# A change to a kernel

A Trainium2 kernel in raw Bass. Each change is traced through the code before it is run; then its result is given, and at the end why.

## The inputs

The reference program's inputs, by name, type and shape:

~~~text
x: float32 [16, 128, 256]
ctx_1024: float32 [16, 128, 256]
mask_SxS2_fk0: float32 [128, 128]
mask_BxS2_bf0: bool [16, 128]
L0_attn_W_in: float32 [256, 512]
L0_attn_conv_w: float32 [256, 1, 3]
L0_attn_W_B: float32 [256, 16]
L0_attn_W_C: float32 [256, 16]
L0_attn_W_delta: float32 [256, 256]
L0_attn_delta_base: float32 [256]
L0_attn_W_tau: float32 [256, 256]
L0_attn_A_log: float32 [256, 16]
L0_attn_W_out: float32 [256, 256]
L0_xattn_Wq: float32 [256, 256]
L0_xattn_bq: float32 [256]
L0_xattn_Wk: float32 [256, 256]
L0_xattn_bk: float32 [256]
L0_xattn_Wv: float32 [256, 256]
L0_xattn_bv: float32 [256]
L0_xattn_Wo: float32 [256, 256]
L0_xattn_bo: float32 [256]
L0_ffn_gate_w: float32 [256, 4]
L0_ffn_gate_b: float32 [4]
L0_ffn_sw1: float32 [2, 256, 1024]
L0_ffn_sb1: float32 [2, 1024]
L0_ffn_sw2: float32 [2, 1024, 256]
L0_ffn_sb2: float32 [2, 256]
L0_ffn_rw1: float32 [4, 256, 1024]
L0_ffn_rb1: float32 [4, 1024]
L0_ffn_rw2: float32 [4, 1024, 256]
L0_ffn_rb2: float32 [4, 256]
L1_attn_Wq: float32 [256, 512]
L1_attn_Wkv: float32 [256, 1024]
L1_attn_Wo: float32 [512, 256]
L1_xattn_W_q: float32 [256, 256]
L1_xattn_b_q: float32 [256]
L1_xattn_W_k: float32 [256, 256]
L1_xattn_b_k: float32 [256]
L1_xattn_W_v: float32 [256, 256]
L1_xattn_b_v: float32 [256]
L1_xattn_W_o: float32 [256, 256]
L1_xattn_b_o: float32 [256]
L1_ffn_Wr: float32 [8, 256]
L1_ffn_br: float32 [8]
L1_ffn_W1: float32 [8, 1024, 256]
L1_ffn_b1: float32 [8, 1024]
L1_ffn_W2: float32 [8, 256, 1024]
L1_ffn_b2: float32 [8, 256]
L1_ffn_gamma: float32 [256]
L1_ffn_beta: float32 [256]
~~~

## The kernel

This version passes the check below. Parts that the changes do not touch are left out, as marked.

~~~python
from contextlib import ExitStack
import numpy as np
import concourse.bass as bass
from concourse import mybir
ALU = mybir.AluOpType
ACT = mybir.ActivationFunctionType
AX = mybir.AxisListType
# ... lines 8 to 13 stand in the diff
KT = DM // P
GB = 4
GROUPS = TILES // GB
GT = GB * SEQ
LN_EPS = 1e-5
class Chain:
    def __init__(self, engine, sem):
        self.engine, self.sem = engine, sem
        self.done, self.base, self.inside = 0, 0, None
    def link(self, instruction):
        instruction.then_inc(self.sem, 1)
        self.done += 1
        self.engine.wait_ge(self.sem, self.base + self.done)
    def enter(self, turn, links):
        self.before, self.links = self.done, links
        self.base, self.done = turn * links + self.before, 0
    def leave(self, turns):
        assert self.done == self.links, (self.done, self.links)
        self.base, self.done = 0, self.before + turns * self.links
class Core:
    def __init__(self, nc, ctx):
        self.nc, self.ctx = nc, ctx
    def sem(self, name):
        return self.ctx.enter_context(self.nc.semaphore(name))
    def stage_sems(self, prefix, names):
        return {n: self.nc.alloc_semaphore(prefix + n) for n in names.split()}
    def retire(self, sems):
        nc, handles = self.nc, list(sems.values())
        numbers = sorted(h.num for h in handles)
        with nc.Block() as block:
            @block.sync
            def _(sp):
                at = 0
                while at < len(numbers):
                    end = at
                    while end + 1 < len(numbers) and numbers[end + 1] == numbers[end] + 1:
                        end += 1
                    sp.sem_clear(range(numbers[at], numbers[end] + 1))
                    at = end + 1
        for h in handles:
            nc.release_semaphore(h)
    def keep(self, name, shape, dt=F32):
        return self.ctx.enter_context(self.nc.sbuf_tensor(name, shape, dt))
def product(nc, out, lhs, rhs, first, last, skip=False):
    (lh, ll), (rh, rl) = lhs, rhs
    nc.tensor.matmul(out, lh, rl, start=first, stop=False, skip_group_check=skip)
    nc.tensor.matmul(out, ll, rh, start=False, stop=False, skip_group_check=skip)
    return nc.tensor.matmul(out, lh, rh, start=False, stop=last, skip_group_check=skip)
def variance(core, dve, chain, variance_ready, tiles=slice(0, TILES)):
# ... lines 63 to 70 left out
    nc.vector.scalar_tensor_tensor(out=var, in0=diff, scalar=0.25, in1=var,
                                   op0=ALU.mult, op1=ALU.add).then_inc(variance_ready, 1)
def inverse_deviation(core, pool, variance_ready, scale_ready, parts=((0, GB), (GB, TILES)), count=1):
    pool.wait_ge(variance_ready, count)
    for start, end in parts:
        core.nc.gpsimd.tensor_tensor(core.ln[:, 3, start:end], core.ln[:, 1, start:end],
                                     core.minus_half[:, start:end], ALU.pow).then_inc(scale_ready, 1)
def split_low(core, dve, raw, split, w_high, w_low):
    for i, (whole, (high, low)) in enumerate(zip(raw, split)):
        dve.wait_ge(w_high, i + 1)
        core.nc.vector.tensor_tensor(low[:], whole, high[:].bitcast(F32), ALU.subtract).then_inc(w_low, 1)
# ... lines 82 to 87 stand in the diff
    ident_set = core.sem("ident_set")
    with nc.Block() as block:
        @block.sync
        def _(sp):
            sp.dma_start(core.x[:], w["x"]).then_inc(x_in, 16)
# ... lines 93 to 98 stand in the diff
                                    fill=1.0, base=0, pattern=[[-1, P]], channel_multiplier=1)
        @block.vector
        def _(dve):
            dve.wait_ge(x_in, 16)
            for t in range(TILES):
                nc.vector.bn_stats(st[:, t, :], core.x[:, t, :])
def state_space(core, w):
    nc, x, ident = core.nc, core.x, core.ident
    STATE = w["A_log"].shape[2]
    PAIRS = STATE // 2
    PAD = SEQ + 2
    EPS_DA = 1e-6
    LEAST_A = -1e16
    with ExitStack() as ctx:
        def sb(name, shape, dt=F32):
            return ctx.enter_context(nc.sbuf_tensor("m_" + name, shape, dt))
        def ps(name, shape):
            return ctx.enter_context(nc.psum_tensor("m_" + name, shape, F32))
# ... lines 117 to 121 left out
        raw = [w_in, w_bc, w_delta, w_tau, w_out]
# ... lines 123 to 132 left out
        xnt = (sb("xnt_hi", [P, KT, GT], F32R), sb("xnt_lo", [P, KT, GT], F32R))
# ... lines 134 to 139 left out
        gate = sb("gate", [P, KT, GT])
# ... lines 141 to 162 left out
        s = core.stage_sems("m_", names)
        FRONT = 3
        def run(engine, front, slot, close, chain=None, links=0):
# ... lines 166 to 487 left out
                def layer_norm(g):
                    for t in range(GB):
                        last = nc.vector.tensor_scalar(xn[:, t, :], x[:, bass.ds(g * GB + t, 1), :].squeeze(1),
                                                       core.ln[:, 0, bass.ds(g * GB + t, 1)],
                                                       core.ln[:, 3, bass.ds(g * GB + t, 1)],
                                                       ALU.subtract, ALU.mult)
                    last.then_inc(s["xn_ready"], 1)
# ... lines 495 to 514 left out
                dve.sem_inc(s["x_updated"], 1)
# ... lines 516 to 674 left out
def cross_attention(core, w, name, masked):
    nc, x, ident = core.nc, core.x, core.ident
    HEADS, HD = 16, DM // 16
# ... lines 678 to 681 left out
    SLOTS = BATCH * ROWS
    UB = 2
    UT, US, UNITS = UB * SEQ, UB * ROWS, BATCH // UB
    TURN, USE, SCALE, HEADS_TURN, PROJECT, ADD = 2, 3, 7, 8, 9, 11
    BODY = 2 * US
    HEAD = ADD
    LOOPS = (SLOTS - HEAD) // BODY
    with ExitStack() as ctx:
        def sb(n, shape, dt=F32):
            return ctx.enter_context(nc.sbuf_tensor(f"{name}_{n}", shape, dt))
        def ps(n):
            return ctx.enter_context(nc.psum_tensor(f"{name}_{n}", [P, GT], F32))
        raw = [sb(n, [P, KT, DM]) for n in ("w_q", "w_k", "w_v", "w_o")]
# ... lines 695 to 705 left out
            keep = sb("keep", [P, TILES, SEQ])
        xn = sb("xn", [P, UB, DM])
        xnt = (sb("xnt_hi", [P, KT, UT], F32R), sb("xnt_lo", [P, KT, UT], F32R))
# ... lines 709 to 718 left out
        mixed = sb("mixed", [P, DM])
# ... lines 720 to 727 left out
        s = core.stage_sems(name + "_", names)
        LOADS = 9 + 2 * masked
        taken = s["scores_taken"] if masked else s["shift_ready"]
        def run(engine, front, step, chain=None, links=0):
# ... lines 732 to 793 left out
                pe.sem_inc(s["out_ready"], 1)
# ... lines 795 to 962 left out
                dve.sem_inc(s["x_updated"], 1)
                def layer_norm(t):
                    for b in range(UB):
                        last = nc.vector.tensor_scalar(xn[:, b, :], x[:, bass.ds(t * UB + b, 1), :].squeeze(1),
                                                       core.ln[:, 0, bass.ds(t * UB + b, 1)],
                                                       core.ln[:, 3, bass.ds(t * UB + b, 1)],
                                                       ALU.subtract, ALU.mult)
                    last.then_inc(s["xn_ready"], 1)
# ... lines 971 to 1058 left out
                        nc.vector.tensor_tensor(xb, xb, ps_p[:, DM:2 * DM], ALU.add).then_inc(s["x_updated"], 1)
# ... lines 1060 to 1070 left out
def experts(core, w, name, shared, routed, softmax_first, out=None):
    nc, x, ident = core.nc, core.x, core.ident
    final = out is not None
    E, PAIRS = shared + routed, (shared + routed) // 2
    FF = w[f"{name}_W1"].shape[3]
    FT = FF // P
    STEPS = 2 * GROUPS * FT
    UP, HID, RING = 3, 3, 4
    LAG = 3
    TOP = 2
    with ExitStack() as ctx:
        def sb(n, shape, dt=F32):
            return ctx.enter_context(nc.sbuf_tensor(f"{name}_{n}", shape, dt))
        def ps(n):
            return ctx.enter_context(nc.psum_tensor(f"{name}_{n}", [P, GT], F32))
        w_r, w_r_hi, w_r_lo = (sb(f"w_r{i}", [P, KT, P], F32R if i else F32) for i in range(3))
        logits_t = sb("logits_t", [routed, TILES * SEQ])
        b_r, b_1, b_2 = sb("b_r", [P, routed]), sb("b_1", [P, E, FT]), sb("b_2", [P, E, DM])
        before = sb("before", [P, routed, routed])
        raw = sb("raw_1", [P, KT, FF]), sb("raw_2", [P, FT, DM])
        w_1 = [(sb(f"w1_hi{j}", [P, KT, FF], F32R), sb(f"w1_lo{j}", [P, KT, FF], F32R)) for j in range(2)]
        w_2 = [(sb(f"w2_hi{j}", [P, FT, DM], F32R), sb(f"w2_lo{j}", [P, FT, DM], F32R)) for j in range(2)]
        zero = sb("zero", [P, 1, 1])
        b_now = sb("b_now", [P, 2, FT])
        xnt = (sb("xnt_hi", [P, KT, TILES * SEQ], F32R), sb("xnt_lo", [P, KT, TILES * SEQ], F32R))
        y = sb("y", [P, TILES, DM]) if final else x
        normal = [y[:, g * GB:(g + 1) * GB, :] for g in range(GROUPS)] if final else \
            [sb(f"xn{g}", [P, GB, DM]) for g in range(2)] * 2
        hid = sb("hid", [P, HID, GT])
        hid_hi, hid_lo = sb("hid_hi", [P, RING, GT], F32R), sb("hid_lo", [P, RING, GT], F32R)
        gates = sb("gates", [P, TILES, E])
        score, excess = sb("score", [P, TILES, routed]), sb("excess", [P, TILES, routed])
        rank, best = sb("rank", [P, TILES, routed]), sb("best", [P, TILES])
        above, equal = (sb(n, [P, TILES, routed, routed]) for n in ("above", "equal"))
        if final:
            gamma, beta = sb("gamma", [P, DM]), sb("beta", [P, DM])
        ps_u = [ps(f"u{i}") for i in range(UP)]
        ps_a = [[ps(f"a{i}{j}") for j in range(2)] for i in range(2)]
        ps_r = ps("r")
        ps_x = [ps_u[0:2], ps_a[0]] * 2
# ... lines 1111 to 1113 left out
        s = core.stage_sems(name + "_", names)
        SMALL = 5 + 2 * final
        def group_of(step):
            return step // (GROUPS * FT), step // FT % GROUPS, step % FT
        with nc.Block() as block:
# ... lines 1119 to 1137 left out
                pool.sem_inc(s["w_split"], 2)
# ... lines 1139 to 1143 left out
                nc.gpsimd.tensor_copy(w_r_hi[:], w_r[:]).then_inc(s["router_ready"], 1)
# ... lines 1145 to 1169 left out
                pe.sem_inc(s["down_done"], RING + GROUPS * FT)
# ... lines 1171 to 1180 left out
                def route(g):
                    pe.wait_ge(s["xn_low"], KT * g + KT)
                    if g >= 2:
                        pe.wait_ge(s["logits_copied"], g - 1)
                    for k in range(KT):
                        last = product(nc, ps_a[1][g % 2][:], [a[:, k, :] for a in (w_r_hi, w_r_lo)],
                                       [a[:, k, g * GT:(g + 1) * GT] for a in xnt], k == 0, k == KT - 1)
                    last.then_inc(s["logits_turned"], 1)
                def turn_back(g):
                    pe.wait_ge(s["logits_copied"], g + 1)
                    for t in range(GB * g, GB * g + GB):
                        last = nc.tensor.transpose(ps_r[:, t * routed:(t + 1) * routed],
                                                   logits_t[:, t * P:(t + 1) * P], ident[0:routed, 0:routed])
                    return last
# ... lines 1195 to 1231 left out
                def copy_logits(g):
                    ac.wait_ge(s["logits_turned"], g + 1)
                    nc.scalar.activation(logits_t[:, g * GT:(g + 1) * GT], ps_a[1][g % 2][0:routed, :],
                                         ACT.Copy).then_inc(s["logits_copied"], 1)
# ... lines 1236 to 1246 left out
                ac.sem_inc(s["hid_ready"], UP)
                ac.sem_inc(s["hid_high"], HID)
# ... lines 1249 to 1267 left out
            def _(dve):
# ... lines 1269 to 1272 left out
                def layer_norm(g):
                    if not final and g >= 2:
                        dve.wait_ge(s["xn_turned"], KT * (g - 1))
                    for t in range(GB):
                        last = normalise(core, normal[g][:, t, :], GB * g + t)
                    last.then_inc(s["xn_ready"], 1)
# ... lines 1279 to 1318 left out
                dve.sem_inc(s["hid_low"], HID)
                dve.sem_inc(s["acc_taken"], 2)
                FIRST_ACC = FT - 1 + LAG + 1
                BIAS_LEAD = 4
                def two_experts(e2, finish):
                    for n in range(STEPS - FT + FIRST_ACC + 1):
                        if n < STEPS:
                            dve.wait_ge(s["hid_high"], HID + e2 * STEPS + n + 1)
                            nc.vector.tensor_tensor(hid_lo[:, n % RING, :], hid[:, n % HID, :],
                                                    hid_hi[:, n % RING, :].bitcast(F32),
                                                    ALU.subtract).then_inc(s["hid_low"], 1)
                        r, late = divmod(n + BIAS_LEAD - FIRST_ACC, FT)
# ... lines 1331 to 1338 left out
                        r, late = divmod(n - FIRST_ACC, FT)
                        if late == 0 and 0 <= r < STEPS // FT:
                            q = e2 * (STEPS // FT) + r
                            j, g, _ = group_of(r * FT)
                            dve.wait_ge(s["down_done"], RING + GROUPS * FT + FT * q + FT)
                            for t in range(GB):
                                yt = y[:, g * GB + t, :]
# ... lines 1346 to 1353 left out
                        r, late = divmod(n - 5 - FIRST_ACC, FT)
# ... lines 1355 to 1362 left out
                def normalise_result(g):
                    dve.wait_ge(s["scale2_ready"], g + 1)
                    dve.wait_ge(s["beta_added"], 1)
# ... lines 1366 to 1370 left out
                    for t in range(g * GB, (g + 1) * GB):
                        last = nc.vector.scalar_tensor_tensor(out=x[:, t, :], in0=y[:, t, :],
                                                              scalar=core.ln[:, 3, t:t + 1], in1=x[:, t, :],
                                                              op0=ALU.mult, op1=ALU.add)
                    last.then_inc(s["x_updated"], 1)
                with dve.Fori(0, PAIRS - 1) as e2:
                    chain.enter(e2, STEPS // FT)
                    two_experts(e2, False)
                    chain.leave(PAIRS - 1)
                two_experts(PAIRS - 1, True)
                if final:
# ... lines 1382 to 1387 stand in the diff
    INNER = HEADS * HD
    SIDES = P // HD
    JT = INNER // P
    VW = HD + 1
    SCALE = 16.0
    LEAST_NORM, LEAST_SUM = 1e-12, 1e-6
    RING = 4
    with ExitStack() as ctx:
        def sb(n, shape, dt=F32):
            return ctx.enter_context(nc.sbuf_tensor(f"a_{n}", shape, dt))
        def ps(n):
            return ctx.enter_context(nc.psum_tensor(f"a_ps_{n}", [P, GT], F32))
        raw = [sb("w_q", [P, KT, INNER]), sb("w_kv", [P, KT, 2 * INNER]), sb("w_o", [P, JT, DM])]
# ... lines 1401 to 1405 left out
        xnt = (sb("xnt_hi", [P, KT, SEQ], F32R), sb("xnt_lo", [P, KT, SEQ], F32R))
# ... lines 1407 to 1413 left out
        mixed = sb("mixed", [P, INNER])
# ... lines 1415 to 1417 left out
        ps_x = ps("x")
# ... lines 1419 to 1423 left out
        s = core.stage_sems("a_", names)
        FIRST, PEELED, LAST = -2, 1, TILES + 1
        LOOPS = (TILES - 4) // RING
        def turns(engine, step, chain=None, links=0):
# ... lines 1428 to 1431 left out
            with engine.Fori(0, LOOPS) as g:
                if chain:
                    chain.enter(g, RING * links)
                for i in range(RING):
                    step(g * RING + PEELED + i, (PEELED + i) % RING, lambda n: True)
                if chain:
                    chain.leave(LOOPS)
            for t in range(PEELED + LOOPS * RING, LAST):
                plain(t)
        with nc.Block() as block:
            @block.sync
# ... lines 1443 to 1448 stand in the diff
                nc.gpsimd.memset(less_scale[:], -SCALE)
                nc.gpsimd.memset(minus_half[:], -0.5).then_inc(s["consts_set"], 1)
                inverse_deviation(core, pool, s["variance_ready"], s["scale_ready"])
                pool.wait_ge(s["consts_set"], 1)
                def step(t, at, on):
# ... lines 1454 to 1464 left out
            def _(pe):
                pe.wait_ge(s["consts_set"], 1)
                def step(t, at, on):
# ... lines 1468 to 1488 left out
                    if on(2):
                        pe.wait_ge(s["xn_ready"], t + 3)
                        if on(-1):
                            pe.wait_ge(s["x_updated"], t)
# ... lines 1493 to 1495 left out
                        last.then_inc(s["xn_turned"], 1)
                    if on(0):
                        pe.wait_ge(s["qt_ready"], t + 1)
                        pe.wait_ge(s["kt_ready"], t + 1)
                        for o in range(SIDES):
                            part = slice(o * HD, (o + 1) * HD)
# ... lines 1502 to 1505 left out
                    if on(2):
                        pe.wait_ge(s["xn_low"], t + 3)
                    if on(-1):
# ... lines 1509 to 1513 left out
                        last.then_inc(s["out_ready"], 1)
# ... lines 1515 to 1565 left out
            def _(dve):
# ... lines 1567 to 1573 left out
                def layer_norm(j, at):
                    nc.vector.tensor_scalar(xn[:, at % RING, :], entry(x, j), core.ln[:, 0, bass.ds(j, 1)],
                                            core.ln[:, 3, bass.ds(j, 1)], ALU.subtract,
                                            ALU.mult).then_inc(s["xn_ready"], 1)
# ... lines 1578 to 1580 left out
                dve.sem_inc(s["x_updated"], 1)
                def step(t, at, on):
# ... lines 1583 to 1606 left out
                        nc.vector.tensor_tensor(xb, xb, ps_x[:, DM:2 * DM], ALU.add).then_inc(s["x_updated"], 1)
                        dve.wait_ge(s["x_updated"], t + 1)
                        nc.vector.bn_stats(entry(core.stats, t - 1), xb)
                    if on(1):
                        dve.wait_ge(s["norm_ready"], t + 2)
                        qk_at = qk[:, (at + 1) % RING].rearrange("p a (h d) -> p (a h) d", d=HD)
                        nc.vector.tensor_tensor(qk_at, qk_at, norm[:, (at + 1) % RING].unsqueeze(2)
                                                .to_broadcast([P, 2 * HEADS, HD]), ALU.mult).then_inc(s["unit_ready"], 1)
# ... lines 1615 to 1635 left out
def rows(a):
# ... lines 1637 to 1640 left out
    at = {f"{name}_W{c}": (f"{prefix}_W{underscore}{c}", turned) for c in "qkvo"}
# ... lines 1642 to 1647 left out
LAYOUT = {
# ... lines 1649 to 1674 left out
    "e1_W1": ("L1_ffn_W1", lambda a: stacked(a.swapaxes(1, 2))),
    "e1_b1": ("L1_ffn_b1", lambda a: a.reshape(len(a), -1, P).transpose(2, 0, 1)),
    "e1_W2": ("L1_ffn_W2", lambda a: stacked(a.swapaxes(1, 2))),
    "e1_b2": ("L1_ffn_b2", as_is),
    "e1_gamma": ("L1_ffn_gamma", as_is),
    "e1_beta": ("L1_ffn_beta", as_is),
# ... lines 1681 to 1686 stand in the diff
def decoder(nc, w, out):
    with ExitStack() as ctx:
        core = Core(nc, ctx)
        core.x = core.keep("x_stream", [P, TILES, DM])
        core.stats = core.keep("stats", [P, TILES, 6])
# ... lines 1692 to 1704 stand in the diff
    nc = bacc.Bacc("TRN2", target_bir_lowering=False, num_devices=1)
    arrays, w = {}, {}
    for name, (source, lay) in LAYOUT.items():
        sources = (source,) if isinstance(source, str) else source
        arrays[name] = lay(*(np.asarray(inputs[n]) for n in sources))
    arrays = {"in_" + n: np.ascontiguousarray(a) for n, a in (arrays | constants()).items()}
# ... lines 1711 to 1716 left out
~~~

## The check

Each version is built for the chip and then run in the instruction-level simulator with its race detector on. The run must end, and the outputs must be finite and agree with the reference within bounds. A version can fail by a data race, a semaphore race, a deadlock, NaN or inf, wrong values, a read of memory that it has not written, or a refusal by the build. The simulator fills memory that was never written with NaN and refuses most reads of bytes that still belong to an earlier tile.

## Change 1, to the kernel above

~~~diff
--- before.py
+++ after.py
@@ -8,6 +8,7 @@
 F32 = mybir.dt.float32
 F32R = mybir.dt.float32r
 U8 = mybir.dt.uint8
+U32 = mybir.dt.uint32
 P = 128
 BATCH, SEQ, DM = 16, 128, 256
 TILES = BATCH
@@ -82,6 +83,9 @@
 def normalise(core, out, tile):
     return core.nc.vector.tensor_scalar(out, core.x[:, tile, :], core.ln[:, 0, tile:tile + 1],
                                         core.ln[:, 3, tile:tile + 1], ALU.subtract, ALU.mult)
+def clear_blocks(core, sp):
+    rows = core.sorted_in.rearrange("(b p) d -> p b d", p=P)
+    sp.dma_start(rows, core.zeros[:].unsqueeze(1).to_broadcast([P, rows.shape[1], DM])).then_inc(core.blocks_cleared, 16)
 def load(core, w):
     nc = core.nc
     x_in, st = core.sem("x_in"), core.stats
@@ -93,6 +97,7 @@
         @block.gpsimd
         def _(pool):
             nc.gpsimd.memset(core.minus_half[:], -0.5)
+            nc.gpsimd.memset(core.zeros[:], 0.0)
             nc.gpsimd.memset(core.ident[:], 0.0).then_inc(ident_set, 1)
             pool.wait_ge(ident_set, 1)
             nc.gpsimd.affine_select(out=core.ident[:], in_=core.ident[:], compare_op=ALU.not_equal,
@@ -1382,6 +1387,453 @@
                     normalise_result(GROUPS - 2)
                     normalise_result(GROUPS - 1)
         core.retire(s)
+def routed_experts(core, w, name, out):
+    nc, x, ident = core.nc, core.x, core.ident
+    E, TOP = w[f"{name}_W1"].shape[0], 2
+    FF = w[f"{name}_W1"].shape[3]
+    FT = FF // P
+    BT, NB = core.block_rows, core.blocks
+    LEVELS = TILES * SEQ // BT
+    UP, HID, RING = 3, 3, 4
+    LAG = 3
+    BODY = 4
+    LOOPS, REST = divmod(NB, BODY)
+    FIRST_OUT = FT - 1 + LAG + 1
+    STORE_OUT, FREE_OUT = FIRST_OUT + 2, FIRST_OUT + 5
+    with ExitStack() as ctx:
+        def sb(n, shape, dt=F32):
+            return ctx.enter_context(nc.sbuf_tensor(f"{name}_{n}", shape, dt))
+        def ps(n):
+            return ctx.enter_context(nc.psum_tensor(f"{name}_{n}", [P, GT], F32))
+        routed = E
+        w_r, w_r_hi, w_r_lo = (sb(f"w_r{i}", [P, KT, P], F32R if i else F32) for i in range(3))
+        logits_t = sb("logits_t", [routed, TILES * SEQ])
+        b_r = sb("b_r", [P, routed])
+        before = sb("before", [P, routed, routed])
+        upper, ones = sb("upper", [P, P]), sb("ones", [P, P])
+        levels = sb("levels", [P, E, LEVELS])
+        numbers = sb("numbers", [P, NB, E])
+        gamma, beta = sb("gamma", [P, DM]), sb("beta", [P, DM])
+        b_1, b_2 = sb("b_1", [P, BODY, FT]), sb("b_2", [P, BODY, DM])
+        raw = sb("raw_1", [P, KT, FF]), sb("raw_2", [P, FT, DM])
+        fetched = [raw[0][:].rearrange("p k (t d) -> p (k t) d", d=DM), raw[1][:]]
+        w_1 = [(sb(f"w1_hi{j}", [P, KT, FF], F32R), sb(f"w1_lo{j}", [P, KT, FF], F32R)) for j in range(2)]
+        w_2 = [(sb(f"w2_hi{j}", [P, FT, DM], F32R), sb(f"w2_lo{j}", [P, FT, DM], F32R)) for j in range(2)]
+        xnt = [(sb(f"xnt_hi{j}", [P, KT, GT], F32R), sb(f"xnt_lo{j}", [P, KT, GT], F32R)) for j in range(2)]
+        y = sb("y", [P, TILES, DM])
+        normal = [y[:, g * GB:(g + 1) * GB, :] for g in range(GROUPS)]
+        block_in = sb("block_in", [P, 2, GB, DM])
+        block_out = sb("block_out", [P, 2, GB, DM])
+        hid = sb("hid", [P, HID, GT])
+        hid_hi, hid_lo = sb("hid_hi", [P, RING, GT], F32R), sb("hid_lo", [P, RING, GT], F32R)
+        score, excess, rank = (sb(n, [P, TILES, E]) for n in ("score", "excess", "rank"))
+        best = sb("best", [P, TILES])
+        above, equal = (hid[:, i:i + 2, :].rearrange("p a (t e f) -> p (a t) e f", e=E, f=E) for i in (0, 0))
+        chosen = sb("chosen", [P, TILES + 1, E])
+        choice = sb("choice", [P, TOP, TILES, E])
+        gates = sb("gates", [P, TILES, E])
+        gate = sb("gate", [P, TOP, TILES])
+        used, start, end = (sb(n, [P, E]) for n in ("used", "start", "end"))
+        place = sb("place", [P, TILES, E])
+        full = sb("full", [P, E, LEVELS])
+        earlier = sb("earlier", [P, E, E])
+        past = sb("past", [P, NB, E])
+        row_f, row = sb("row_f", [P, TOP, TILES]), sb("row", [P, TOP, TILES], U32)
+        owner_f, owner = sb("owner_f", [P, NB]), sb("owner", [P, NB], U32)
+        ps_u = [ps(f"u{i}") for i in range(UP)]
+        ps_a = [[ps(f"a{i}{j}") for j in range(2)] for i in range(2)]
+        ps_r = ps("r")
+        ps_x = [ps_u[0:2], ps_a[0]] * 2
+        counts = ps_u[2][:, 0:(TILES + 1) * E].rearrange("p (t e) -> p t e", e=E)
+        names = ("small_loaded w1_loaded w2_loaded w_high w_split router_ready variance_ready scale_ready xn_ready "
+                 "xn_turned xn_high xn_low columns_set logits_turned logits_copied logits_ready excess_ready exp_ready "
+                 "chosen_ready counts_ready table_ready sorted_ready block_loaded_0 block_loaded_1 block_turned block_high block_low "
+                 "up_ready hid_ready hid_high hid_low down_done out_ready out_stored out_free fetched_0 fetched_1 mixed "
+                 "variance2_ready scale2_ready beta_added x_updated stored chain")
+        s = core.stage_sems(name + "_", names)
+        SMALL = 9
+        def rows_of(dram, n):
+            return dram.rearrange("(b p) d -> p b d", p=P)[:, bass.ds(n * GB, GB), :]
+        def run(engine, body, chain=None, links=0):
+            with engine.Fori(0, LOOPS) as k:
+                if chain:
+                    chain.enter(k, links)
+                body(k, BODY)
+                if chain:
+                    chain.leave(LOOPS)
+            body(LOOPS, REST)
+        def steps(k, size):
+            return [(i, k * (BODY * FT) + i) for i in range(size * FT + FREE_OUT - FT + 1)]
+        def more(k, size, j):
+            return size == BODY or j + 1 < size
+        with nc.Block() as block:
+            @block.sync
+            def _(sp):
+                sp.dma_start(w_r[:, :, 0:routed], w[f"{name}_Wr"]).then_inc(s["small_loaded"], 16)
+                for t, n in ((before, "before"), (upper, "upper"), (levels, "levels"), (numbers, "numbers")):
+                    sp.dma_start(t[:], w[f"{name}_{n}"]).then_inc(s["small_loaded"], 16)
+                for t, n in ((b_r, "br"), (gamma, "gamma"), (beta, "beta")):
+                    sp.dma_start(t[:], w[f"{name}_{n}"].partition_broadcast(P)).then_inc(s["small_loaded"], 16)
+                sp.wait_ge(s["table_ready"], 1)
+                def body(k, size):
+                    for j in range(size):
+                        n = k * BODY + j
+                        e = sp.value_load(owner[0:1, bass.ds(n, 1)], min_val=0, max_val=E - 1)
+                        sp.wait_ge(s["w_split"], 4 * n + 2)
+                        sp.dma_start(raw[0][:], w[f"{name}_W1"][bass.ds(e, 1)].squeeze(0)).then_inc(s["w1_loaded"], 16)
+                        sp.dma_start(b_1[:, j, :], w[f"{name}_b1"][:, bass.ds(e, 1), :].squeeze(1)).then_inc(s["w1_loaded"], 16)
+                        sp.wait_ge(s["w_split"], 4 * n + 4)
+                        sp.dma_start(raw[1][:], w[f"{name}_W2"][bass.ds(e, 1)].squeeze(0)).then_inc(s["w2_loaded"], 16)
+                        sp.dma_start(b_2[:, j, :], w[f"{name}_b2"][bass.ds(e, 1)].squeeze(0).partition_broadcast(P)
+                                     ).then_inc(s["w2_loaded"], 16)
+                        sp.wait_ge(s["sorted_ready"], 16 * TOP * TILES)
+                        sp.wait_ge(s["block_turned"], KT * n + KT)
+                        sp.dma_start(block_in[:, j % 2], rows_of(core.sorted_in, n)).then_inc(
+                            s[f"block_loaded_{j % 2}"], 16)
+                run(sp, body)
+                for g in range(GROUPS):
+                    sp.wait_ge(s["x_updated"], g + 1)
+                    sp.dma_start(out[:, g * GB:(g + 1) * GB, :],
+                                 x[:, g * GB:(g + 1) * GB, :]).then_inc(s["stored"], 16)
+                sp.wait_ge(s["stored"], 16 * GROUPS)
+            @block.gpsimd
+            def _(pool):
+                nc.gpsimd.memset(ones[:], 1.0)
+                nc.gpsimd.memset(chosen[:, TILES:, :], 0.0)
+                nc.gpsimd.memset(w_r[:, :, routed:], 0.0).then_inc(s["columns_set"], 1)
+                inverse_deviation(core, pool, s["variance_ready"], s["scale_ready"])
+                pool.wait_ge(s["columns_set"], 1)
+                pool.wait_ge(s["small_loaded"], 16 * (SMALL - 1))
+                nc.gpsimd.tensor_copy(w_r_hi[:], w_r[:]).then_inc(s["router_ready"], 1)
+                pool.wait_ge(s["router_ready"], 1)
+                nc.gpsimd.tensor_tensor(w_r_lo[:], w_r[:], w_r_hi[:].bitcast(F32),
+                                        ALU.subtract).then_inc(s["router_ready"], 1)
+                pool.wait_ge(core.blocks_cleared, 16)
+                pool.wait_ge(s["table_ready"], 1)
+                for t in range(TILES):
+                    for c in range(TOP):
+                        nc.gpsimd.indirect_dma_start(core.sorted_in, bass.IndirectOffsetOnAxis(ap=row[:, c, t:t + 1], axis=0),
+                                                     y[:, t, :], None).then_inc(s["sorted_ready"], 16)
+                nc.gpsimd.tensor_tensor(x[:], x[:], beta[:].unsqueeze(1).to_broadcast([P, TILES, DM]),
+                                        ALU.add).then_inc(s["beta_added"], 1)
+                pool.wait_ge(s["out_stored"], 16 * NB)
+                pool.wait_ge(s["w_split"], 4 + 4 * NB)
+                for g in range(GROUPS):
+                    if g >= 2:
+                        pool.wait_ge(s["mixed"], g - 1)
+                    for t in range(GB):
+                        for c in range(TOP):
+                            nc.gpsimd.indirect_dma_start(
+                                fetched[g % 2][:, TOP * t + c, :], None, core.sorted_out,
+                                bass.IndirectOffsetOnAxis(ap=row[:, c, g * GB + t:g * GB + t + 1], axis=0)
+                            ).then_inc(s[f"fetched_{g % 2}"], 16)
+                    if g:
+                        inverse_deviation(core, pool, s["variance2_ready"], s["scale2_ready"],
+                                          (((g - 1) * GB, g * GB),), g)
+                inverse_deviation(core, pool, s["variance2_ready"], s["scale2_ready"],
+                                  ((TILES - GB, TILES),), GROUPS)
+            @block.tensor
+            def _(pe):
+                pe.sem_inc(s["down_done"], RING)
+                pe.sem_inc(s["block_turned"], 2 * KT)
+                pe.wait_ge(s["router_ready"], 2)
+                def turn(g):
+                    pe.wait_ge(s["xn_ready"], g + 1)
+                    if g >= 2:
+                        pe.wait_ge(s["xn_low"], KT * (g - 1))
+                    for k in range(KT):
+                        for t in range(GB):
+                            last = nc.tensor.transpose(ps_x[g][k][:, t * P:(t + 1) * P],
+                                                       normal[g][:, t, k * P:(k + 1) * P], ident[:])
+                        last.then_inc(s["xn_turned"], 1)
+                def route(g):
+                    pe.wait_ge(s["xn_low"], KT * g + KT)
+                    if g >= 2:
+                        pe.wait_ge(s["logits_copied"], g - 1)
+                    for k in range(KT):
+                        last = product(nc, ps_a[1][g % 2][:], [a[:, k, :] for a in (w_r_hi, w_r_lo)],
+                                       [a[:, k, :] for a in xnt[g % 2]], k == 0, k == KT - 1)
+                    last.then_inc(s["logits_turned"], 1)
+                def turn_back(g):
+                    pe.wait_ge(s["logits_copied"], g + 1)
+                    for t in range(GB * g, GB * g + GB):
+                        last = nc.tensor.transpose(ps_r[:, t * routed:(t + 1) * routed],
+                                                   logits_t[:, t * P:(t + 1) * P], ident[0:routed, 0:routed])
+                    return last
+                turn(0)
+                turn(1)
+                for g in range(GROUPS):
+                    route(g)
+                    if g + 2 < GROUPS:
+                        turn(g + 2)
+                    if g:
+                        turn_back(g - 1)
+                turn_back(GROUPS - 1).then_inc(s["logits_ready"], 1)
+                pe.wait_ge(s["chosen_ready"], 1)
+                nc.tensor.matmul(counts.rearrange("p t e -> p (t e)"), upper[:], chosen[:].rearrange("p t e -> p (t e)"),
+                                 start=True, stop=False, skip_group_check=True)
+                for t in range(TILES):
+                    after = TILES - t
+                    last = nc.tensor.matmul(counts[:, t + 1:, :], ones[:],
+                                            chosen[:, t:t + 1, :].to_broadcast([P, after, E]),
+                                            start=False, stop=t == TILES - 1, skip_group_check=True)
+                last.then_inc(s["counts_ready"], 1)
+                def turn_block(n, half_n, j, k, first=False):
+                    if k == 0:
+                        pe.wait_ge(s[f"block_loaded_{j % 2}"], 16 * half_n + 16)
+                        if not first:
+                            pe.wait_ge(s["block_low"], KT * n)
+                    else:
+                        pe.wait_ge(s["block_low"], KT * n + k)
+                    for t in range(GB):
+                        last = nc.tensor.transpose(ps_r[:, t * P:(t + 1) * P],
+                                                   block_in[:, j % 2, t, k * P:(k + 1) * P], ident[:])
+                    last.then_inc(s["block_turned"], 1)
+                for k in range(KT):
+                    turn_block(0, 0, 0, k, True)
+                def body(b, size):
+                    for i, m in steps(b, size):
+                        j, f = divmod(i, FT)
+                        n = b * BODY + j
+                        if j < size:
+                            if f == 0:
+                                pe.wait_ge(s["w_split"], 4 + 4 * n + 2)
+                                pe.wait_ge(s["block_low"], KT * n + KT)
+                            pe.wait_ge(s["hid_ready"], m + 1)
+                            for k in range(KT):
+                                last = product(nc, ps_u[i % UP][:], [a[:, k, f * P:(f + 1) * P] for a in w_1[j % 2]],
+                                               [a[:, k, :] for a in xnt[j % 2]], k == 0, k == KT - 1)
+                            last.then_inc(s["up_ready"], 1)
+                        d = i - LAG
+                        if 0 <= d < size * FT:
+                            j2, f2 = divmod(d, FT)
+                            n2 = b * BODY + j2
+                            if f2 == 0:
+                                pe.wait_ge(s["w_split"], 4 + 4 * n2 + 4)
+                                pe.wait_ge(s["out_ready"], n2 + 1)
+                            pe.wait_ge(s["hid_low"], HID + m - LAG + 1)
+                            for t in range(GB):
+                                acc = ps_a[j2 % 2][t // 2][:, (t % 2) * DM:(t % 2 + 1) * DM]
+                                last = product(nc, acc, [a[:, d % RING, t * P:(t + 1) * P] for a in (hid_hi, hid_lo)],
+                                               [a[:, f2, :] for a in w_2[j2 % 2]], f2 == 0 and t % 2 == 0,
+                                               f2 == FT - 1, skip=True)
+                            last.then_inc(s["down_done"], 1)
+                        if f in (1, 3) and j < size and more(b, size, j):
+                            turn_block(n + 1, b * (BODY // 2) + (j + 1) // 2, j + 1, f // 2)
+                run(pe, body)
+            @block.scalar
+            def _(ac):
+                nc.scalar.preload_act_table(ACT.Exp)
+                def copy_logits(g):
+                    ac.wait_ge(s["logits_turned"], g + 1)
+                    nc.scalar.activation(logits_t[:, g * GT:(g + 1) * GT], ps_a[1][g % 2][0:routed, :],
+                                         ACT.Copy).then_inc(s["logits_copied"], 1)
+                for g in range(GROUPS):
+                    if g >= 2:
+                        copy_logits(g - 2)
+                    for k in range(KT):
+                        ac.wait_ge(s["xn_turned"], KT * g + k + 1)
+                        nc.scalar.activation(xnt[g % 2][0][:, k, :], ps_x[g][k][:], ACT.Copy).then_inc(s["xn_high"], 1)
+                copy_logits(GROUPS - 2)
+                copy_logits(GROUPS - 1)
+                ac.wait_ge(s["excess_ready"], 1)
+                nc.scalar.activation(excess[:], excess[:], ACT.Exp).then_inc(s["exp_ready"], 1)
+                ac.sem_inc(s["hid_ready"], UP)
+                ac.sem_inc(s["hid_high"], HID)
+                ac.sem_inc(s["out_free"], 2)
+                nc.scalar.preload_act_table(ACT.Relu)
+                def weights_high(n, j, q):
+                    loaded = s["w1_loaded"] if q < 2 else s["w2_loaded"]
+                    ac.wait_ge(loaded, 32 * n + 32)
+                    hi, whole = (w_1 if q < 2 else w_2)[j % 2][0][:], raw[q // 2][:]
+                    a = q % 2
+                    part = slice(a * (hi.shape[1] // 2), (a + 1) * (hi.shape[1] // 2))
+                    nc.scalar.activation(hi[:, part], whole[:, part], ACT.Copy).then_inc(s["w_high"], 1)
+                def block_high(n, j, k):
+                    ac.wait_ge(s["block_turned"], 2 * KT + KT * n + k + 1)
+                    nc.scalar.activation(xnt[j % 2][0][:, k, :], ps_r[:], ACT.Copy).then_inc(s["block_high"], 1)
+                for q in range(4):
+                    weights_high(0, 0, q)
+                for k in range(KT):
+                    block_high(0, 0, k)
+                def body(b, size):
+                    for i, m in steps(b, size):
+                        j, f = divmod(i, FT)
+                        n = b * BODY + j
+                        if j < size:
+                            ac.wait_ge(s["up_ready"], m + 1)
+                            ac.wait_ge(s["hid_low"], m + 1)
+                            nc.scalar.activation(hid[:, i % HID, :], ps_u[i % UP][:], ACT.Relu,
+                                                 bias=b_1[:, j, f:f + 1]).then_inc(s["hid_ready"], 1)
+                        if 0 <= i - 1 < size * FT:
+                            ac.wait_ge(s["hid_ready"], UP + m)
+                            ac.wait_ge(s["down_done"], m)
+                            nc.scalar.activation(hid_hi[:, (i - 1) % RING, :], hid[:, (i - 1) % HID, :],
+                                                 ACT.Copy).then_inc(s["hid_high"], 1)
+                        if j < size and more(b, size, j):
+                            if f in (2, 4):
+                                block_high(n + 1, j + 1, f // 2 - 1)
+                            if f >= 4:
+                                weights_high(n + 1, j + 1, f - 4)
+                        j2, late = divmod(i - STORE_OUT, FT)
+                        if late == 0 and 0 <= j2 < size:
+                            n2 = b * BODY + j2
+                            ac.wait_ge(s["out_ready"], 2 + n2 + 1)
+                            ac.dma_start(rows_of(core.sorted_out, n2), block_out[:, j2 % 2]).then_inc(s["out_stored"], 16)
+                        j2, late = divmod(i - FREE_OUT, FT)
+                        if late == 0 and 0 <= j2 < size:
+                            n2 = b * BODY + j2
+                            ac.wait_ge(s["out_stored"], 16 * n2 + 16)
+                            ac.sem_inc(s["out_free"], 1)
+                run(ac, body)
+            @block.vector
+            def _(dve):
+                chain = Chain(dve, s["chain"])
+                link = chain.link
+                variance(core, dve, chain, s["variance_ready"])
+                dve.wait_ge(s["scale_ready"], 1)
+                def layer_norm(g):
+                    for t in range(GB):
+                        last = normalise(core, normal[g][:, t, :], GB * g + t)
+                    last.then_inc(s["xn_ready"], 1)
+                layer_norm(0)
+                dve.wait_ge(s["scale_ready"], 2)
+                for g in range(GROUPS):
+                    if g + 1 < GROUPS:
+                        layer_norm(g + 1)
+                    for k in range(KT):
+                        dve.wait_ge(s["xn_high"], KT * g + k + 1)
+                        nc.vector.tensor_tensor(xnt[g % 2][1][:, k, :], ps_x[g][k][:],
+                                                xnt[g % 2][0][:, k, :].bitcast(F32), ALU.subtract).then_inc(s["xn_low"], 1)
+                dve.wait_ge(s["small_loaded"], 16 * (SMALL - 1))
+                dve.wait_ge(s["logits_ready"], 1)
+                wide = [P, TILES, E]
+                link(nc.vector.tensor_tensor(score[:], ps_r[:, 0:TILES * E].rearrange("p (t e) -> p t e", e=E),
+                                             b_r[:].unsqueeze(1).to_broadcast(wide), ALU.add))
+                link(nc.vector.tensor_reduce(best[:], score[:], AX.X, ALU.max))
+                nc.vector.tensor_tensor(excess[:], score[:], best[:].unsqueeze(2).to_broadcast(wide),
+                                        ALU.subtract).then_inc(s["excess_ready"], 1)
+                square = [P, TILES, E, E]
+                other = score[:].unsqueeze(2).to_broadcast(square)
+                own = score[:].unsqueeze(3).to_broadcast(square)
+                link(nc.vector.tensor_tensor(equal, other, own, ALU.is_equal))
+                link(nc.vector.tensor_tensor(equal, equal, before[:].unsqueeze(1).to_broadcast(square), ALU.mult))
+                link(nc.vector.tensor_reduce(rank[:], equal, AX.X, ALU.add))
+                link(nc.vector.tensor_tensor(above, other, own, ALU.is_gt))
+                link(nc.vector.tensor_reduce(place[:], above, AX.X, ALU.add))
+                link(nc.vector.tensor_tensor(rank[:], rank[:], place[:], ALU.add))
+                nc.vector.tensor_scalar(chosen[:, 0:TILES, :], rank[:], float(TOP), None,
+                                        ALU.is_lt).then_inc(s["chosen_ready"], 1)
+                dve.wait_ge(s["chosen_ready"], 1)
+                for c in range(TOP):
+                    last = nc.vector.tensor_scalar(choice[:, c], rank[:], float(c), None, ALU.is_equal)
+                link(last)
+                dve.wait_ge(s["exp_ready"], 1)
+                link(nc.vector.tensor_tensor(excess[:], chosen[:, 0:TILES, :], excess[:], ALU.mult))
+                link(nc.vector.tensor_reduce(best[:], excess[:], AX.X, ALU.add))
+                link(nc.vector.reciprocal(best[:], best[:]))
+                link(nc.vector.tensor_tensor(gates[:], excess[:], best[:].unsqueeze(2).to_broadcast(wide), ALU.mult))
+                for c in range(TOP):
+                    link(nc.vector.tensor_tensor(excess[:], choice[:, c], gates[:], ALU.mult))
+                    link(nc.vector.tensor_reduce(gate[:, c], excess[:], AX.X, ALU.add))
+                dve.wait_ge(s["counts_ready"], 1)
+                link(nc.vector.tensor_tensor(full[:], counts[:, TILES, :].unsqueeze(2).to_broadcast([P, E, LEVELS]),
+                                             levels[:], ALU.is_gt))
+                link(nc.vector.tensor_reduce(used[:], full[:], AX.X, ALU.add))
+                link(nc.vector.tensor_tensor(earlier[:], before[:], used[:].unsqueeze(1).to_broadcast([P, E, E]),
+                                             ALU.mult))
+                link(nc.vector.tensor_reduce(start[:], earlier[:], AX.X, ALU.add))
+                link(nc.vector.tensor_tensor(end[:], start[:], used[:], ALU.add))
+                link(nc.vector.tensor_scalar(start[:], start[:], float(BT), None, ALU.mult))
+                link(nc.vector.tensor_tensor(place[:], counts[:, 0:TILES, :], start[:].unsqueeze(1).to_broadcast(wide),
+                                             ALU.add))
+                for c in range(TOP):
+                    link(nc.vector.tensor_tensor(excess[:], choice[:, c], place[:], ALU.mult))
+                    link(nc.vector.tensor_reduce(row_f[:, c], excess[:], AX.X, ALU.add))
+                nc.vector.tensor_copy(row[:], row_f[:])
+                link(nc.vector.tensor_tensor(past[:], numbers[:], end[:].unsqueeze(1).to_broadcast([P, NB, E]), ALU.is_ge))
+                link(nc.vector.tensor_reduce(owner_f[:], past[:], AX.X, ALU.add))
+                link(nc.vector.tensor_scalar(owner_f[:], owner_f[:], float(E - 1), None, ALU.min))
+                nc.vector.tensor_copy(owner[:], owner_f[:]).then_inc(s["table_ready"], 1)
+                dve.sem_inc(s["w_split"], 4)
+                dve.sem_inc(s["hid_low"], HID)
+                dve.sem_inc(s["out_ready"], 2)
+                def weights_low(n, j, q):
+                    dve.wait_ge(s["w_high"], 4 * n + q + 1)
+                    high, low = (w_1 if q < 2 else w_2)[j % 2]
+                    size = high.shape[1] // 2
+                    part = slice(q % 2 * size, (q % 2 + 1) * size)
+                    nc.vector.tensor_tensor(low[:, part], raw[q // 2][:, part], high[:, part].bitcast(F32),
+                                            ALU.subtract).then_inc(s["w_split"], 1)
+                def block_low(n, j, k):
+                    dve.wait_ge(s["block_high"], KT * n + k + 1)
+                    nc.vector.tensor_tensor(xnt[j % 2][1][:, k, :], ps_r[:], xnt[j % 2][0][:, k, :].bitcast(F32),
+                                            ALU.subtract).then_inc(s["block_low"], 1)
+                for q in range(4):
+                    weights_low(0, 0, q)
+                for k in range(KT):
+                    block_low(0, 0, k)
+                def body(b, size):
+                    for i, m in steps(b, size):
+                        j, f = divmod(i, FT)
+                        n = b * BODY + j
+                        if j < size:
+                            dve.wait_ge(s["hid_high"], HID + m + 1)
+                            nc.vector.tensor_tensor(hid_lo[:, i % RING, :], hid[:, i % HID, :],
+                                                    hid_hi[:, i % RING, :].bitcast(F32),
+                                                    ALU.subtract).then_inc(s["hid_low"], 1)
+                        if j < size and more(b, size, j):
+                            if f in (2, 4):
+                                block_low(n + 1, j + 1, f // 2 - 1)
+                            if f >= 4:
+                                weights_low(n + 1, j + 1, f - 4)
+                        j2, late = divmod(i - FIRST_OUT, FT)
+                        if late == 0 and 0 <= j2 < size:
+                            n2 = b * BODY + j2
+                            dve.wait_ge(s["down_done"], RING + FT * n2 + FT)
+                            dve.wait_ge(s["out_free"], n2 + 1)
+                            for h in range(2):
+                                last = nc.vector.tensor_tensor(
+                                    block_out[:, j2 % 2, 2 * h:2 * h + 2, :],
+                                    ps_a[j2 % 2][h][:].rearrange("p (t d) -> p t d", d=DM),
+                                    b_2[:, j2, :].unsqueeze(1).to_broadcast([P, 2, DM]), ALU.add)
+                            last.then_inc(s["out_ready"], 1)
+                run(dve, body)
+                def mix(g):
+                    dve.wait_ge(s[f"fetched_{g % 2}"], 16 * TOP * GB * (g // 2 + 1))
+                    for c in range(TOP):
+                        for t in range(GB):
+                            yt = y[:, g * GB + t, :]
+                            last = nc.vector.scalar_tensor_tensor(
+                                out=yt, in0=fetched[g % 2][:, TOP * t + c, :],
+                                scalar=gate[:, c, g * GB + t:g * GB + t + 1], in1=yt, op0=ALU.mult, op1=ALU.add)
+                        if c == 0:
+                            link(last)
+                    last.then_inc(s["mixed"], 1)
+                    dve.wait_ge(s["mixed"], g + 1)
+                    for t in range(g * GB, (g + 1) * GB):
+                        last = nc.vector.bn_stats(core.stats[:, t, :], y[:, t, :])
+                    link(last)
+                    variance(core, dve, chain, s["variance2_ready"], slice(g * GB, (g + 1) * GB))
+                def normalise_result(g):
+                    dve.wait_ge(s["scale2_ready"], g + 1)
+                    dve.wait_ge(s["beta_added"], 1)
+                    for t in range(g * GB, (g + 1) * GB):
+                        last = nc.vector.scalar_tensor_tensor(out=y[:, t, :], in0=y[:, t, :],
+                                                              scalar=core.ln[:, 0, t:t + 1], in1=gamma[:],
+                                                              op0=ALU.subtract, op1=ALU.mult)
+                    link(last)
+                    for t in range(g * GB, (g + 1) * GB):
+                        last = nc.vector.scalar_tensor_tensor(out=x[:, t, :], in0=y[:, t, :],
+                                                              scalar=core.ln[:, 3, t:t + 1], in1=x[:, t, :],
+                                                              op0=ALU.mult, op1=ALU.add)
+                    last.then_inc(s["x_updated"], 1)
+                for g in range(GROUPS):
+                    mix(g)
+                    if g:
+                        normalise_result(g - 1)
+                normalise_result(GROUPS - 1)
+        core.retire(s)
 def self_attention(core, w):
     nc, x, ident = core.nc, core.x, core.ident
     HEADS, HD = 8, 64
@@ -1443,6 +1895,7 @@
             def _(sp):
                 for t, n in zip(raw, ("Wq", "Wkv", "Wo")):
                     sp.dma_start(t[:], w[f"a_{n}"]).then_inc(s[f"{n}_loaded"], 16)
+                clear_blocks(core, sp)
             @block.gpsimd
             def _(pool):
                 nc.gpsimd.memset(v[:, :, :, HD:VW], 1.0)
@@ -1681,6 +2134,10 @@
 }
 def constants():
     at = {"side": np.kron(np.eye(P // 16), np.ones((16, 1))).astype(np.float32)}
+    at["e1_upper"] = np.triu(np.ones((P, P), np.float32), 1)
+    at["e1_levels"] = np.broadcast_to(np.arange(TILES * SEQ // GT, dtype=np.float32) * GT, (P, 8, TILES * SEQ // GT))
+    blocks = (2 * TILES * SEQ + 8 * (GT - 1)) // GT
+    at["e1_numbers"] = np.broadcast_to(np.arange(blocks, dtype=np.float32)[:, None], (P, blocks, 8))
     for name, n in (("e0", 4), ("e1", 8)):
         at[f"{name}_before"] = np.broadcast_to(np.tril(np.ones((n, n), np.float32), -1), (P, n, n))
     return at
@@ -1692,13 +2149,20 @@
         core.ln = core.keep("ln", [P, 4, TILES])
         core.minus_half = core.keep("minus_half", [P, TILES])
         core.ident = core.keep("ident", [P, P])
+        experts_1, core.block_rows = w["e1_W1"].shape[0], GT
+        core.blocks = (2 * TILES * SEQ + experts_1 * (GT - 1)) // GT
+        core.sorted_in, core.sorted_out = (
+            nc.dram_tensor(name, (core.blocks * GT, DM), F32, kind="Internal").ap()
+            for name in ("sorted_in", "sorted_out"))
+        core.zeros = core.keep("zeros", [P, DM])
+        core.blocks_cleared = core.sem("blocks_cleared")
         load(core, w)
         state_space(core, w)
         cross_attention(core, w, "x0", masked=False)
         experts(core, w, "e0", shared=2, routed=4, softmax_first=True)
         self_attention(core, w)
         cross_attention(core, w, "x1", masked=True)
-        experts(core, w, "e1", shared=0, routed=8, softmax_first=False, out=out)
+        routed_experts(core, w, "e1", out)
 def kernel(**inputs):
     import concourse.bacc as bacc
     from concourse.bass_utils import run_bass_kernel_spmd
~~~

### Trace

1. Hunks in order.
 - `U32` is defined.
 - `clear_blocks` issues one DMA, zeros into `sorted_in`, semaphore `blocks_cleared`.
 - `load` gains a memset of `core.zeros`.
 - `routed_experts` is new: three PSUM groups (`ps_u` 3, `ps_a` 4, `ps_r` 1), DRAM `sorted_in` and `sorted_out`, and its own semaphores.
 - `self_attention` calls `clear_blocks` on SP.
 - Constants `e1_upper`, `e1_levels`, `e1_numbers` are added.
 - `decoder` adds two DRAM tensors, `zeros`, one semaphore, and swaps the last stage.

2. Shapes. GT = 512. `fetched[..][:, TOP * t + c]` reaches index 7. Weight quarters at `f - 4` for q 0..3 fit FT = 8, FF = 1024, and then `raw[0]` gives 2*4 = 8 rows of 256. NB = (4096 + 8*511)//512 = 15, the same in `constants`. The sum of ceil(c/512) over eight experts is at most 15, so every row fits. LOOPS, REST = 3, 3.

3. Space. PSUM takes 3+4+1 = 8 banks. SBUF bytes per partition: weights split 65536, raw 16384, xnt 16384, y 16384, block_in/out 16384, hid 6144, hid_hi/lo 16384, logits 8192, b_2 4096, w_r 3072, the rest near 10 KB. That is about 179 KB in decimal, plus 18.6 KB of visible core tiles: about 197 KB against about 208 KiB. It fits by about 15 KB.

4. Small loads. SMALL = 9, but 1+4+3 = 8 DMAs are issued. Is a wait unreachable? All waits say `16 * (SMALL - 1)` = 128, which is the full total.

5. Router. `turn(g)` for g>=2 waits `xn_low` KT*(g-1), the consumption of g-2. ACT overwrites `xnt[g % 2]` after `copy_logits(g - 2)`, whose wait `logits_turned` g-1 covers the reads of route(g-2). PE `turn_back(0)` needs `logits_copied` 1, which ACT makes at g=2 without needing anything later from PE. `turn_back(1)` needs 2, made at the start of ACT's g=3. No cycle.

6. Are `above` and `equal` wrongly one buffer? Both are `hid[:, 0:2]`, 1024 elements = 16*8*8. `equal` is reduced into `rank` under a link before `above` is written, and `above` goes to `place`. The lifetimes do not meet.

7. Counts. `upper[k,m]` = 1 for m>k gives an exclusive prefix. For t, `counts[:, t + 1:]` has 16-t entries, equal to `after`. Entry 16 is the total; its chosen column is zeroed by Pool before `columns_set`, which reaches PE through `router_ready` 2. The start flag clears the bank once, and all columns are written by that matmul, so the later ones add. `used` = ceil(count/512) by four levels, `start` sums f<e, and `end` is formed before `start` is scaled. `owner` counts the ends passed, clamped to 7. All values are exact in fp32.

8. Scatter. Pool waits `blocks_cleared` 16 and `table_ready` 1; `row` is copied before `owner` on the same queue. 32 scatters reach 512, and SP waits 16*2*16 = 512, the whole total. Rows are unique: the prefix differs per token and ranges per expert are disjoint. Padding rows hold zeros, so there is no NaN. `zeros` is set in `load` and read two stages or more later.

9. Weight ring. SP loads raw[0] for n after `w_split` 4n+2; weights_low(n-1, q=1) gives 4+4(n-1)+2 = 4n+2. For raw[1], 4n+4 likewise. ACT waits 32n+32, both DMAs of that n, and n+1 is issued only after this use, so no later DMA fills the count. `b_1` slot j is rewritten at n+4 after low(n+3), long after the relus of n. `b_2` slot j is read at step 11 of block n, while its rewrite waits for step 7 of block n+2.

10. Block input. `block_turned` starts at 4. SP waits 2n+2, meaning block n-2 was turned. PE waits 16*half_n+16: j=3 gives half 2b+2 for block 4b+4, correct; j=0 gives 2b for 4b+1. `ps_r` is rewritten after `block_low` KT*n, then KT*n+1. At f=3 PE needs block_low k=0, which DVE does at f=2 after hid_high of f=2. ACT produces that at step 3, after `up` 3, which PE issues before the turn. No cycle.

11. Suspicion: `i % HID` and `i % UP` use local i, and 32 % 3 = 2. Does the next body's slot 0 (last used at i=30) get overwritten early? `hid_ready` m+1 alone covers only index m-3. But PE's last down in the body, d=31 at i=34, waits `hid_low` 3+32b+34-3+1 = 32b+35, thus all lows and with them all relus. ACT at i=37 waits `out_ready` of the last block, which follows all downs. The drain closes it. RING 4 divides 32.

12. Rings within a body. hid_hi of index m-1 waits `down_done` >= m: 4+(m-5)+1 = m. Good. Relu waits `hid_low` m+1, index m-3. Before block n+1 quarters are written at f=4, ACT has waited `up_ready` of block n, so w_1 of n-1 is free; w_2 of n-1 was last read at PE step 2, before up 6.

13. Output. `out_ready` starts at 2, PE waits n2+1, so block n2-2 was evacuated. `out_free` likewise. The store is at +13, its wait at +16, the next store at +21: one in flight, so 16*n2+16 is exact. The last free is i = 24+16 = 40, range(41) includes it; with size 3, 32 is included in range(33).

14. Combination. Pool waits `out_stored` 240 and `w_split` 64 (4+60), so raw is free. Each group adds 128 to `fetched_{g%2}`; group 2 starts after `mixed` 1 and DVE waits 256. normalise_result(0) needs scale2 1, made in Pool's g=1 after variance2 1 from mix(0). The last pair ends after the loop. `x += beta` happens after DVE's reads of x, and DVE waits `beta_added`. y is rewritten only after the gathers, downstream of all scatters.

15. Operands. DVE reads one PSUM tensor at most (ps_x, counts, ps_r, ps_a), GpSimd touches none, and the indirect DMAs are issued from GpSimd, which the Trainium skill's DMA page names for indirect patterns. Between producer and reader on DVE each dependent pair has a link or a wait.

16. Weighing. No definite fault was found. The riskiest new access is the set of indirect scatters into `sorted_in` next to the clear and the block loads; `pool.wait_ge(core.blocks_cleared, 16)` and SP's wait for 512 close it. What remains is how overlapping in-flight scatters on one DRAM tensor are judged, and their rows are disjoint. The forecast is a pass.

Verdict before the run: it passes the check (chance of passing: 80 in 100).

### Result

The version passed the check.

## Why change 1 passed

A near version failed with a semaphore race:

~~~text
SemaphoreRace: PE (I-11440) waits for semaphore $173 e1_block_loaded >= 16, which can be met by SP (I-10862) (incremented it to 16) and also by SP (I-10910) (incremented it to 32): on hardware the wait may pass after either.
~~~

From that version to this one (the hunks that bear on the fault; 6 others are left out):

~~~diff
--- before.py
+++ after.py
@@ -1447,6 +1448,6 @@
         names = ("small_loaded w1_loaded w2_loaded w_high w_split router_ready variance_ready scale_ready xn_ready "
                  "xn_turned xn_high xn_low columns_set logits_turned logits_copied logits_ready excess_ready exp_ready "
-                 "chosen_ready counts_ready table_ready sorted_ready block_loaded block_turned block_high block_low "
-                 "up_ready hid_ready hid_high hid_low down_done out_ready out_stored out_free fetched_ready mixed "
+                 "chosen_ready counts_ready table_ready sorted_ready block_loaded_0 block_loaded_1 block_turned block_high block_low "
+                 "up_ready hid_ready hid_high hid_low down_done out_ready out_stored out_free fetched_0 fetched_1 mixed "
                  "variance2_ready scale2_ready beta_added x_updated stored chain")
         s = core.stage_sems(name + "_", names)
@@ -1488,5 +1489,6 @@
                         sp.wait_ge(s["sorted_ready"], 16 * TOP * TILES)
                         sp.wait_ge(s["block_turned"], KT * n + KT)
-                        sp.dma_start(block_in[:, j % 2], rows_of(core.sorted_in, n)).then_inc(s["block_loaded"], 16)
+                        sp.dma_start(block_in[:, j % 2], rows_of(core.sorted_in, n)).then_inc(
+                            s[f"block_loaded_{j % 2}"], 16)
                 run(sp, body)
                 for g in range(GROUPS):
@@ -1577,7 +1579,7 @@
                                             start=False, stop=t == TILES - 1, skip_group_check=True)
                 last.then_inc(s["counts_ready"], 1)
-                def turn_block(n, j, k, first=False):
+                def turn_block(n, half_n, j, k, first=False):
                     if k == 0:
-                        pe.wait_ge(s["block_loaded"], 16 * n + 16)
+                        pe.wait_ge(s[f"block_loaded_{j % 2}"], 16 * half_n + 16)
                         if not first:
                             pe.wait_ge(s["block_low"], KT * n)
@@ -1589,5 +1591,5 @@
                     last.then_inc(s["block_turned"], 1)
                 for k in range(KT):
-                    turn_block(0, 0, k, True)
+                    turn_block(0, 0, 0, k, True)
                 def body(b, size):
                     for i, m in steps(b, size):
@@ -1618,5 +1620,5 @@
                             last.then_inc(s["down_done"], 1)
                         if f in (1, 3) and j < size and more(b, size, j):
-                            turn_block(n + 1, j + 1, f // 2)
+                            turn_block(n + 1, b * (BODY // 2) + (j + 1) // 2, j + 1, f // 2)
                 run(pe, body)
             @block.scalar
~~~

The weak place is the pair of block loads in flight. `block_turned` starts at `2 * KT` = 4. SP's `sp.wait_ge(s["block_turned"], KT * n + KT)` asks 2 for block 0 and 4 for block 1, so neither load waits for PE. The other waits before block 1's load (`w_split` 6 and 8, `sorted_ready` 512) do not follow PE's turn of block 0 either.

With the single `block_loaded`, both loads could be outstanding when PE waited for 16. The message says exactly that: I-10862 raised it to 16, I-10910 to 32, and either may meet the wait. They are the loads of blocks 0 and 1: SP issues the block loads in order and each adds 16.

Here `s[f"block_loaded_{j % 2}"]` separates them. The next increment of `block_loaded_0` is block 2's, which needs `block_turned` 6 = 4 + 2. That is reached only after both turns of block 0, hence after PE's wait. PE's threshold follows the split: `b * (BODY // 2) + (j + 1) // 2` gives 2b for block 4b+1 and 2b+2 for block 4b+4.

The deciding rule is in the message, and the Trainium skill's DMA page gives the chip's reason: a DMA's engines finish independently, so two DMAs in flight on one semaphore can fill each other's count. Wrong data on a chip from the near version is not run.

The trace in hindsight. The forecast was right. Step 10 decided it: SP's wait of 2n+2 means block n-2 was turned, and PE's thresholds match the split semaphores. It stops short of saying why two semaphores are needed: loads n and n+1 can be in flight together. Steps 9 and 13 do apply that completion-count question, to the weight loads and the stores.

Recounted: NB 15, 128 for the small loads, 512 for the scatters, 32b+35 in the drain, `w_split` 64, `out_stored` 240.

Step 16 names the scatters as the riskiest access. Its open doubt about how overlapping scatters on one DRAM tensor are judged is settled for the checker by the pass, not for the chip.

To carry over. When a double-buffered DMA load is added, check whether load n+1 can be issued before the consumer's wait for load n. If it can, and its issue does not wait for load n to complete either, a wait that counts load n alone needs a semaphore of its own for each buffer, with the threshold counted per buffer across loop bodies.
